# A change to a kernel

A Trainium2 kernel in Tile for eight cores. Each change is traced through the code before it is run; then its result is given, and at the end why.

## The inputs

From the reference program:

~~~python
kernel_name = 'mk_recurrent_d1_jaxref_r4_74a9dc'
~~~

The reference program's inputs, by name, type and shape, before any split over the cores:

~~~text
L0_attn_x: bfloat16 [8, 512, 256]
L0_attn_Wq: bfloat16 [256, 256]
L0_attn_bq: bfloat16 [256]
L0_attn_Wdown: bfloat16 [256, 64]
L0_attn_bdown: bfloat16 [64]
L0_attn_Wup: bfloat16 [64, 512]
L0_attn_bup: bfloat16 [512]
L0_attn_Wout: bfloat16 [256, 256]
L0_attn_bout: bfloat16 [256]
L0_ffn_W_qkv: bfloat16 [256, 768]
L0_ffn_b_qkv: bfloat16 [768]
L0_ffn_W_gate: bfloat16 [256, 8]
L0_ffn_b_gate: bfloat16 [8]
L0_ffn_W_experts: bfloat16 [8, 256, 256]
L0_ffn_b_experts: bfloat16 [8, 256]
~~~

## The kernel

This version passes the check below.

~~~python
import ml_dtypes
import numpy as np
import concourse.bass as bass
import concourse.tile as tile
from concourse import mybir
from concourse.libnrt import (
    PhysicalAddress,
    get_dma_mask_from_physical,
    logical_to_physical_core_id,
)
_N_CORES = 8
F32 = mybir.dt.float32
BF16 = mybir.dt.bfloat16
ACTF = mybir.ActivationFunctionType
ALU = mybir.AluOpType
AX = mybir.AxisListType
ENG = mybir.EngineType
T, D, H, HD, E, DL = 512, 256, 16, 16, 8, 64
NT = T // 128
NG = 4
def input_shard_spec():
    return {"L0_attn_x": (("core_a", "core_b", "hbm"), None, None)}
def _view(t, off, dims):
    b = t[:] if not isinstance(t, bass.AP) else t
    return bass.AP(b.tensor, b.offset + off, [b.ap[0], *[list(d) for d in dims]])
def _route(arm):
    base = arm.logical - arm.logical % 8
    phys = lambda r: logical_to_physical_core_id(base + r, arm.node_id_4, trn_type="TRN2")
    dst = phys(0)
    masks = [get_dma_mask_from_physical(phys(r), dst) for r in range(8)]
    return arm.logical % 8, masks, PhysicalAddress.from_phys(dst, node_id=arm.node_id_4)
def kernel(tc: tile.TileContext, ins: dict, outs: list) -> None:
    nc = tc.nc
    ins = {k: v[tuple(slice(None) for _ in v.shape)] for k, v in ins.items()}
    x_in = ins["L0_attn_x"][0]
    out = outs[0][:, :, :]
    ident_d = nc.inline_tensor(np.eye(128, dtype=np.float32).astype(ml_dtypes.bfloat16), name="ident_c")
    ind_d = nc.inline_tensor(np.repeat(np.eye(8, dtype=np.float32), 16, axis=0).astype(ml_dtypes.bfloat16), name="ind_c")
    with (
        tc.tile_pool(name="const", bufs=1) as cp,
        tc.tile_pool(name="work", bufs=2) as wp,
        tc.tile_pool(name="pp", bufs=4) as pp,
        tc.tile_pool(name="sc", bufs=2, space=bass.MemoryType.PSUM) as scp,
        tc.tile_pool(name="acc", bufs=1, space=bass.MemoryType.PSUM) as accp,
        tc.tile_pool(name="misc", bufs=3, space=bass.MemoryType.PSUM) as mp,
        tc.tile_pool(name="dram", bufs=1, space=bass.MemoryType.DRAM) as dp,
    ):
        recv = cp.tile([128, 8, NT, D], BF16, name="recv")
        with tc.collective(
            replica_groups=[list(range(8))], shared_outs=[recv[:]], sems=NT
        ) as cc:
            _body(tc, nc, ins, x_in, out, ident_d, ind_d, cp, wp, pp, scp, accp, mp, dp, recv, cc)
def _body(tc, nc, ins, x_in, out, ident_d, ind_d, cp, wp, pp, scp, accp, mp, dp, recv, cc):
    x_sb = cp.tile([128, NT, D], BF16, name="x_sb")
    xv = x_in.rearrange("(t p) d -> p t d", p=128)
    nc.sync.dma_start(out=x_sb[:, 0:2, :], in_=xv[:, 0:2, :])
    nc.scalar.dma_start(out=x_sb[:, 2:4, :], in_=xv[:, 2:4, :])
    wqkv = cp.tile([128, 2, 3 * D], BF16, name="wqkv")
    wqv = ins["L0_ffn_W_qkv"].rearrange("(k p) c -> p k c", p=128)
    nc.sync.dma_start(out=wqkv[:, 0, :], in_=wqv[:, 0, :])
    nc.scalar.dma_start(out=wqkv[:, 1, :], in_=wqv[:, 1, :])
    ident = cp.tile([128, 128], BF16, name="ident")
    nc.gpsimd.dma_start(out=ident[:], in_=ident_d[:, :])
    bqkv = cp.tile([1, 3 * D], BF16, name="bqkv")
    nc.scalar.dma_start(out=bqkv[:], in_=ins["L0_ffn_b_qkv"].unsqueeze(0))
    wg = cp.tile([128, 2, E], BF16, name="wg")
    nc.sync.dma_start(out=wg[:], in_=ins["L0_ffn_W_gate"].rearrange("(k p) c -> p k c", p=128))
    bg = cp.tile([128, E], BF16, name="bg")
    nc.sync.dma_start(out=bg[:], in_=ins["L0_ffn_b_gate"].unsqueeze(0).broadcast_to([128, E]))
    wdn = cp.tile([128, 2, DL], BF16, name="wdn")
    nc.sync.dma_start(out=wdn[:], in_=ins["L0_attn_Wdown"].rearrange("(k p) c -> p k c", p=128))
    bdn = cp.tile([1, DL], BF16, name="bdn")
    nc.sync.dma_start(out=bdn[:], in_=ins["L0_attn_bdown"].unsqueeze(0))
    wup = cp.tile([128, 2 * D], BF16, name="wup")
    nc.gpsimd.memset(wup[:], 0.0)
    nc.sync.dma_start(out=wup[0:DL, :], in_=ins["L0_attn_Wup"][:, :])
    nc.sync.dma_start(out=wup[DL:DL + 1, :], in_=ins["L0_attn_bup"].unsqueeze(0))
    wq = cp.tile([128, 2, D], BF16, name="wq")
    nc.sync.dma_start(out=wq[:], in_=ins["L0_attn_Wq"].rearrange("(k p) c -> p k c", p=128))
    bqb = cp.tile([128, D], BF16, name="bqb")
    nc.sync.dma_start(out=bqb[:], in_=ins["L0_attn_bq"].unsqueeze(0).broadcast_to([128, D]))
    we = cp.tile([128, 2, E, D], BF16, name="we")
    for k in range(2):
        nc.sync.dma_start(
            out=we[:, k, :, :],
            in_=ins["L0_ffn_W_experts"][:, k * 128:(k + 1) * 128, :].rearrange("e p f -> p e f"),
        )
    be = cp.tile([128, D], BF16, name="be")
    nc.gpsimd.memset(be[:], 0.0)
    nc.sync.dma_start(out=be[0:E, :], in_=ins["L0_ffn_b_experts"][:, :])
    nc.sync.dma_start(out=be[32:33, :], in_=ins["L0_ffn_b_qkv"][2 * D:3 * D].unsqueeze(0))
    wo = cp.tile([128, 2, D], BF16, name="wo")
    nc.sync.dma_start(out=wo[:], in_=ins["L0_attn_Wout"].rearrange("(k p) c -> p k c", p=128))
    bo = cp.tile([128, D], BF16, name="bo")
    nc.sync.dma_start(out=bo[:], in_=ins["L0_attn_bout"].unsqueeze(0).broadcast_to([128, D]))
    ones = cp.tile([1, 1], BF16, name="ones")
    nc.vector.memset(ones[:], 1.0)
    eps = cp.tile([128, 1], F32, name="eps")
    nc.vector.memset(eps[:], 1e-5)
    kbd = [cp.tile([128, T // 16, 128], BF16, name=f"kbd{i}") for i in range(2)]
    vbd = [cp.tile([128, T // 16, 128], BF16, name=f"vbd{i}") for i in range(2)]
    for i in range(2):
        nc.vector.memset(kbd[i][:], 0.0)
    ind = cp.tile([128, 8], BF16, name="ind")
    nc.gpsimd.dma_start(out=ind[:], in_=ind_d[:, :])
    latT = cp.tile([128, T], BF16, name="latT")
    nc.gpsimd.memset(latT[DL:128, :], 0.0)
    nc.gpsimd.memset(latT[DL:DL + 1, :], 1.0)
    vF = cp.tile([128, NT, H, HD + 1], BF16, name="vF")
    nc.gpsimd.memset(vF[:, :, :, HD:HD + 1], 1.0)
    cT = cp.tile([128, T], BF16, name="cT")
    nc.gpsimd.memset(cT[:], 0.0)
    nc.gpsimd.memset(cT[32:33, :], 1.0)
    io = cp.tile([128, E], F32, name="io")
    for e in range(E):
        nc.gpsimd.memset(io[:, e:e + 1], float(e))
    for i in range(2):
        nc.gpsimd.memset(vbd[i][:], 0.0)
    warm = cp.tile([128, 512], BF16, name="warm")
    nc.vector.memset(warm[:], 0.0)
    wps = mp.tile([128, 512], F32, name="wps", tag="misc")
    for _ in range(14):
        nc.tensor.matmul(wps[:], lhsT=warm[:, 0:128], rhs=warm[:], start=True, stop=True)
    st = cp.tile([128, NT, 6], F32, name="st")
    mv = cp.tile([128, NT, 2], F32, name="mv")
    sd = cp.tile([128, NT], F32, name="sd")
    rstd = cp.tile([128, NT], F32, name="rstd")
    xn = cp.tile([128, NT, D], BF16, name="xn")
    xnT = cp.tile([128, 2, T], BF16, name="xnT")
    nc.scalar.activation(out=sd[:, 0:1], in_=eps[:], func=ACTF.Sqrt)
    for hf in range(2):
        h2 = slice(2 * hf, 2 * hf + 2)
        for t in (2 * hf, 2 * hf + 1):
            nc.vector.bn_stats(out=st[:, t, :], in_=x_sb[:, t, :])
            nc.vector.bn_aggr(out=mv[:, t, :], in_=st[:, t, :])
        nc.scalar.activation(out=sd[:, h2], in_=mv[:, h2, 1], func=ACTF.Sqrt, bias=eps[:, 0:1])
    edum = cp.tile([128, 1], F32, name="edum")
    nc.scalar.activation(out=edum[:], in_=sd[:, 3:4], func=ACTF.Exp, scale=0.0)
    for hf in range(2):
        h2 = slice(2 * hf, 2 * hf + 2)
        nc.vector.reciprocal(out=rstd[:, h2], in_=sd[:, h2])
        pt = scp.tile([128, 2, 2 * T], BF16, name="pt", tag="sc")
        for t in (2 * hf, 2 * hf + 1):
            nc.vector.tensor_scalar(
                out=xn[:, t, :], in0=x_sb[:, t, :], scalar1=mv[:, t, 0:1], scalar2=rstd[:, t:t + 1],
                op0=ALU.subtract, op1=ALU.mult,
            )
            for k in range(2):
                nc.tensor.transpose(
                    out=pt[:, k, (t % 2) * 128:(t % 2 + 1) * 128], in_=xn[:, t, k * 128:(k + 1) * 128],
                    identity=ident[:]
                )
        nc.vector.tensor_copy(out=xnT[:, :, hf * 256:hf * 256 + 256], in_=pt[:, :, 0:256])
    def cols(g, i):
        b, o = divmod(g, 2)
        s = i * D + 128 * b + 16 * o
        return slice(s, s + 128)
    def head(g, j):
        b, o = divmod(g, 2)
        return 8 * b + 2 * j + o
    pbq = mp.tile([128, 512], F32, name="pbq", tag="misc")
    for g in range(NG):
        for i in range(2):
            nc.tensor.matmul(pbq[:, 2 * g + i:2 * g + i + 1], lhsT=bqkv[0:1, cols(g, i)], rhs=ones[0:1, 0:1],
                             start=True, stop=True)
    nc.tensor.matmul(pbq[0:DL, 8:9], lhsT=bdn[0:1, :], rhs=ones[0:1, 0:1], start=True, stop=True)
    bF = cp.tile([128, 2 * NG], F32, name="bF")
    nc.vector.tensor_copy(out=bF[:], in_=pbq[:, 0:8])
    bd = cp.tile([DL, 1], F32, name="bd")
    nc.vector.tensor_copy(out=bd[:], in_=pbq[0:DL, 8:9])
    qkF = [cp.tile([128, 2, T], BF16, name=f"qkF{g}") for g in range(NG)]
    def projF(g, n=1):
        w = T // n
        for hf in range(n):
            cs = slice(hf * w, hf * w + w)
            for i in range(2):
                ps = mp.tile([128, 512], F32, name="ps", tag="misc")
                for k in range(2):
                    nc.tensor.matmul(ps[:, 0:w], lhsT=wqkv[:, k, cols(g, i)], rhs=xnT[:, k, cs],
                                     start=(k == 0), stop=(k == 1))
                bias = bF[:, 2 * g + i:2 * g + i + 1]
                if i == 1:
                    nc.scalar.activation(out=qkF[g][:, i, cs], in_=ps[:, 0:w], func=ACTF.Identity, bias=bias)
                else:
                    nc.vector.tensor_scalar(out=qkF[g][:, i, cs], in0=ps[:, 0:w], scalar1=bias, scalar2=None,
                                            op0=ALU.add)
    def projVF(t2):
        ps = mp.tile([128, 512], F32, name="ps", tag="misc")
        for t in (2 * t2, 2 * t2 + 1):
            for k in range(2):
                nc.tensor.matmul(
                    ps[:, (t % 2) * D:(t % 2 + 1) * D], lhsT=xnT[:, k, t * 128:(t + 1) * 128],
                    rhs=wqkv[:, k, 2 * D:3 * D], start=(k == 0), stop=(k == 1),
                )
        nc.vector.tensor_copy(
            out=vF[:, 2 * t2:2 * t2 + 2, :, 0:HD], in_=ps[:].rearrange("p (t h d) -> p t h d", t=2, h=H)
        )
    moe_sb = cp.tile([128, NT, D], F32, name="moe_sb")
    s_sb = cp.tile([128, NT, D], F32, name="s_sb")
    acc = {}
    def scores(c, g, js, sc):
        for kt in range(NT):
            for i, j in enumerate(js):
                r = slice(32 * j, 32 * j + 16)
                nc.tensor.matmul(
                    sc[:, i, kt * 128:(kt + 1) * 128], lhsT=qkF[g][r, 1, kt * 128:(kt + 1) * 128],
                    rhs=qkF[g][r, 0, c * 128:(c + 1) * 128], start=True, stop=True,
                )
    def pvmul(c, g, js, p):
        if c not in acc:
            acc[c] = [accp.tile([128, H, HD + 1], F32, name="accF", tag="acc"), 0]
        a = acc[c][0]
        for i, j in enumerate(js):
            h = head(g, j)
            for kt in range(NT):
                nc.tensor.matmul(a[:, h, :], lhsT=p[:, i, kt * 128:(kt + 1) * 128], rhs=vF[:, kt, h, :],
                                 start=(kt == 0), stop=(kt == NT - 1))
            acc[c][1] += 1
        if acc[c][1] == H:
            fin(c)
    def fin(c):
        a = acc[c][0]
        rec = wp.tile([128, H], F32, name="recF")
        nc.vector.reciprocal(out=rec[:], in_=a[:, :, HD])
        z = wp.tile([128, D], F32, name="z")
        nc.vector.tensor_tensor(out=z[:].rearrange("p (h d) -> p h d", h=H), in0=a[:, :, 0:HD],
                                in1=rec[:].unsqueeze(2).broadcast_to([128, H, HD]), op=ALU.mult)
        nc.vector.tensor_tensor(out=z[:], in0=z[:], in1=moe_sb[:, c, :], op=ALU.add)
        th = wp.tile([128, D], F32, name="th")
        nc.scalar.activation(out=th[:], in_=z[:], func=ACTF.Tanh, scale=0.5)
        u = wp.tile([128, D], F32, name="u")
        nc.vector.tensor_tensor(out=u[:], in0=z[:], in1=s_sb[:, c, :], op=ALU.mult)
        w = wp.tile([128, D], F32, name="w")
        nc.vector.scalar_tensor_tensor(out=w[:], in0=th[:], scalar=1.0, in1=u[:], op0=ALU.add, op1=ALU.mult)
        y = cp.tile([128, D], BF16, name=f"y{c}")
        nc.vector.tensor_tensor(out=y[:], in0=w[:], in1=x_sb[:, c, :], op=ALU.add)
        send(c, y)
    def send(c, y):
        for arm in tc.SwitchCoreId([ENG.Pool]):
            rank, masks, dst = _route(arm)
            cc.remote_dma(
                recv[:, rank, c, :], y[:], remote_sem=cc.sems[c], pid=dst.pnc, routing_id=dst.rid,
                dma_engine_mask=masks[rank],
            )
    def store(c):
        ov = out.rearrange("r (c p) d -> c p r d", p=128)
        for arm in tc.SwitchCoreId([ENG.Pool, ENG.SP]):
            rank, masks, dst = _route(arm)
            if rank == 0:
                cc.wait_inc(cc.sems[c], sum(m.bit_count() for m in masks), acquire=[recv[:, :, c, :]])
                nc.sync.dma_start(out=ov[c], in_=recv[:, :, c, :])
    NB = T // 8
    bo2 = cp.tile([128, D], F32, name="bo2")
    nc.gpsimd.tensor_scalar(out=bo2[:], in0=bo[:], scalar1=0.5, scalar2=None, op0=ALU.mult)
    qd = cp.tile([128, NT, HD, H], BF16, name="qd")
    kd = cp.tile([128, NT, HD, H], BF16, name="kd")
    vn = cp.tile([128, NT, H, HD], BF16, name="vn")
    qD = dp.tile([T, D], BF16, name="qD")
    kD = dp.tile([T, D], BF16, name="kD")
    vD = dp.tile([T, D], BF16, name="vD")
    oD = dp.tile([T, D], BF16, name="oD")
    dD = dp.tile([T, H], F32, name="dD")
    qx = [cp.tile([128, NB // 2, H], BF16, name=f"qx{i}") for i in range(2)]
    def lat(hf):
        cs = slice(hf * 256, hf * 256 + 256)
        pl = mp.tile([128, 512], F32, name="pl", tag="misc")
        for k in range(2):
            nc.tensor.matmul(pl[0:DL, 0:256], lhsT=wdn[:, k, :], rhs=xnT[:, k, cs], start=(k == 0), stop=(k == 1))
        nc.vector.tensor_scalar(out=latT[0:DL, cs], in0=pl[0:DL, 0:256], scalar1=bd[:, 0:1], scalar2=None, op0=ALU.add)
    def L_proj(t):
        ts_ = slice(t * 128, (t + 1) * 128)
        pk = mp.tile([128, 512], F32, name="pk", tag="misc")
        nc.tensor.matmul(pk[:], lhsT=latT[:, ts_], rhs=wup[:], start=True, stop=True)
        pkv = pk[:].rearrange("p (g d) -> p g d", g=H)
        nc.vector.tensor_copy(out=kd[:, t, :, :], in_=pkv[:, :, 0:16].rearrange("p g d -> p d g"))
        nc.vector.tensor_copy(out=vn[:, t, :, :], in_=pkv[:, :, 16:32])
        pq = mp.tile([128, 512], F32, name="pq", tag="misc")
        for k in range(2):
            nc.tensor.matmul(pq[:, 0:D], lhsT=xnT[:, k, ts_], rhs=wq[:, k, :], start=(k == 0), stop=(k == 1))
        nc.vector.tensor_tensor(
            out=qd[:, t, :, :], in0=pq[:, 0:D].rearrange("p (h d) -> p d h", h=H),
            in1=bqb[:].rearrange("p (h d) -> p d h", h=H), op=ALU.add,
        )
    def L_shuffle(hf):
        rows, tt = slice(hf * 256, hf * 256 + 256), slice(2 * hf, 2 * hf + 2)
        n = slice(hf * (NB // 2), (hf + 1) * (NB // 2))
        for sb, dr in ((kd, kD), (qd, qD), (vn, vD)):
            nc.sync.dma_start(out=dr[rows, :].rearrange("(t p) c -> p t c", p=128),
                              in_=sb[:, tt, :, :].rearrange("p t a b -> p t (a b)"))
        for eng, dr, bd_ in ((nc.sync, kD, kbd), (nc.gpsimd, vD, vbd)):
            src = dr[rows, :].rearrange("(n t) (d g) -> t d n g", t=8, d=16)
            for t8 in range(8):
                eng.dma_start(out=bd_[hf][16 * t8:16 * t8 + 16, :, 16 * t8:16 * t8 + 16], in_=src[t8])
            if dr is kD:
                nc.sync.dma_start(out=qx[hf][:], in_=qD[rows, :].rearrange("(n t) (d h) -> (t d) n h", t=8, d=16))
    et, dn = {}, {}
    def L_scores(hf):
        ps = mp.tile([128, NB // 2, H], F32, name="psS", tag="misc")
        for n in range(NB // 2):
            nc.tensor.matmul(ps[:, n, :], lhsT=kbd[hf][:, n, :], rhs=qx[hf][:, n, :], start=True, stop=True)
        et[hf] = wp.tile([128, NB // 2, H], BF16, name="et")
        nc.scalar.activation(out=et[hf][:], in_=ps[:], func=ACTF.Exp, scale=0.25)
    def L_pv(hf):
        rows = slice(hf * 256, hf * 256 + 256)
        tt = slice(2 * hf, 2 * hf + 2)
        pd = mp.tile([128, NB // 2, H], F32, name="psD", tag="misc")
        nc.tensor.matmul(pd[0:8].rearrange("p n h -> p (n h)"), lhsT=ind[:], rhs=et[hf][:].rearrange("p n h -> p (n h)"),
                         start=True, stop=True)
        dS = wp.tile([8, NB // 2, H], F32, name="dS")
        nc.vector.tensor_copy(out=dS[:], in_=pd[0:8])
        nc.sync.dma_start(out=dD[rows, :].rearrange("(n t) h -> t n h", t=8), in_=dS[:])
        po = mp.tile([128, NB // 2, H], F32, name="psO", tag="misc")
        for n in range(NB // 2):
            nc.tensor.matmul(po[:, n, :], lhsT=vbd[hf][:, n, :], rhs=et[hf][:, n, :], start=True, stop=True)
        oS = wp.tile([128, NB // 2, H], BF16, name="oS")
        nc.vector.tensor_copy(out=oS[:], in_=po[:])
        nc.sync.dma_start(out=oD[rows, :].rearrange("(n t) (d h) -> (t d) n h", t=8, d=16), in_=oS[:])
        dt_ = wp.tile([128, 2, H], F32, name="dt")
        nc.sync.dma_start(out=dt_[:], in_=dD[rows, :].rearrange("(t p) h -> p t h", p=128))
        ot = wp.tile([128, 2, HD, H], BF16, name="ot")
        nc.sync.dma_start(out=ot[:].rearrange("p t d h -> p t (d h)"), in_=oD[rows, :].rearrange("(t p) c -> p t c", p=128))
        dn[hf] = [dt_, ot]
    def L_out(hf):
        dt_, ot = dn[hf]
        rc = wp.tile([128, 2, H], F32, name="rcL")
        nc.vector.reciprocal(out=rc[:], in_=dt_[:])
        o = wp.tile([128, 2, H, HD], BF16, name="oL")
        for i in range(2):
            t = 2 * hf + i
            nc.vector.tensor_tensor(out=o[:, i, :, :].rearrange("p h d -> p d h"), in0=ot[:, i, :, :],
                                    in1=rc[:, i, :].unsqueeze(1).broadcast_to([128, HD, H]), op=ALU.mult)
            po = mp.tile([128, 2, 512], BF16, name="po", tag="misc")
            for k in range(2):
                nc.tensor.transpose(out=po[:, k, 0:128], in_=_view(o, i * D + k * 128, [[1, 128]]), identity=ident[:])
            oT = wp.tile([128, 2, 128], BF16, name="oT")
            nc.vector.tensor_copy(out=oT[:], in_=po[:, :, 0:128])
            pso = mp.tile([128, 512], F32, name="pso", tag="misc")
            for k in range(2):
                nc.tensor.matmul(pso[:, 0:D], lhsT=oT[:, k, :], rhs=wo[:, k, :], start=(k == 0), stop=(k == 1))
            nc.vector.scalar_tensor_tensor(out=s_sb[:, t, :], in0=pso[:, 0:D], scalar=0.5, in1=bo2[:],
                                           op0=ALU.mult, op1=ALU.add)
    def gating():
        pg = mp.tile([128, 512], F32, name="pg", tag="misc")
        for t in range(NT):
            for k in range(2):
                nc.tensor.matmul(pg[:, t * E:(t + 1) * E], lhsT=xnT[:, k, t * 128:(t + 1) * 128],
                                 rhs=wg[:, k, :], start=(k == 0), stop=(k == 1))
        lg = cp.tile([128, NT, E], F32, name="lg")
        nc.vector.tensor_tensor(
            out=lg[:], in0=pg[:, 0:NT * E].rearrange("p (t e) -> p t e", t=NT),
            in1=bg[:].unsqueeze(1).broadcast_to([128, NT, E]), op=ALU.add,
        )
        m8 = cp.tile([128, NT, E], F32, name="m8")
        i8 = cp.tile([128, NT, E], mybir.dt.uint32, name="i8")
        for t in range(NT):
            nc.vector.max(out=m8[:, t, :], in_=lg[:, t, :])
            nc.vector.max_index(out=i8[:, t, :], in_max=m8[:, t, :], in_values=lg[:, t, :])
        idx = cp.tile([128, NT, 2], F32, name="idx")
        nc.vector.tensor_copy(out=idx[:], in_=i8[:, :, 0:2])
        dl = cp.tile([128, NT, E], F32, name="dl")
        nc.vector.tensor_tensor(out=dl[:], in0=lg[:], in1=m8[:, :, 0:1].broadcast_to([128, NT, E]), op=ALU.subtract)
        eg = cp.tile([128, NT, E], F32, name="eg")
        nc.scalar.activation(out=eg[:], in_=dl[:], func=ACTF.Exp)
        sg = cp.tile([128, NT], F32, name="sg")
        nc.vector.tensor_reduce(out=sg[:], in_=eg[:], axis=AX.X, op=ALU.add)
        rg = cp.tile([128, NT], F32, name="rg")
        nc.vector.reciprocal(out=rg[:], in_=sg[:])
        mk = cp.tile([128, NT, 2, E], F32, name="mk")
        iob = io[:].unsqueeze(1).broadcast_to([128, NT, E])
        for i in range(2):
            nc.vector.tensor_tensor(out=mk[:, :, i, :], in0=iob, in1=idx[:, :, i:i + 1].broadcast_to([128, NT, E]),
                                    op=ALU.is_equal)
        nc.vector.tensor_tensor(out=mk[:, :, 0, :], in0=mk[:, :, 0, :], in1=mk[:, :, 1, :], op=ALU.add)
        nc.vector.tensor_tensor(out=eg[:], in0=eg[:], in1=rg[:].unsqueeze(2).broadcast_to([128, NT, E]), op=ALU.mult)
        cb = cp.tile([128, NT, E], BF16, name="cb")
        nc.vector.tensor_tensor(out=cb[:], in0=eg[:], in1=mk[:, :, 0, :], op=ALU.mult)
        pc = mp.tile([128, 1024], BF16, name="pc", tag="misc")
        for t in range(NT):
            nc.tensor.transpose(out=pc[0:E, t * 128:(t + 1) * 128], in_=cb[:, t, :], identity=ident[:])
        nc.vector.tensor_copy(out=cT[0:E, :], in_=pc[0:E, 0:T])
        cd = dp.tile([E, T], BF16, name="cd")
        nc.sync.dma_start(out=cd[:], in_=cT[0:E, :])
        cbc = cp.tile([128, E, T], BF16, name="cbc")
        nc.sync.dma_start(out=cbc[:], in_=cd[:].unsqueeze(0).broadcast_to([128, E, T]))
        return cT, cbc
    st_moe = {}
    def moe_xs(e0):
        cT, cbc = st_moe["c"]
        if e0 == 0:
            st_moe["xs"] = cp.tile([128, E, 2, T], BF16, name="xs")
        xs = st_moe["xs"]
        for e in (e0, e0 + 1):
            nc.vector.tensor_tensor(
                out=xs[:, e, :, :], in0=xnT[:], in1=cbc[:, e, :].unsqueeze(1).broadcast_to([128, 2, T]), op=ALU.mult
            )
    def moe_mm(t):
        cT, xs = st_moe["c"][0], st_moe["xs"]
        pm = mp.tile([128, 512], F32, name="pm", tag="misc")
        ts_ = slice(t * 128, (t + 1) * 128)
        nc.tensor.matmul(pm[:, 0:D], lhsT=cT[:, ts_], rhs=be[:], start=True, stop=False)
        for e in range(E):
            for k in range(2):
                nc.tensor.matmul(pm[:, 0:D], lhsT=xs[:, e, k, ts_], rhs=we[:, k, e, :],
                                 start=False, stop=(e == E - 1 and k == 1))
        nc.vector.tensor_copy(out=moe_sb[:, t, :], in_=pm[:, 0:D])
    def gate():
        st_moe["c"] = gating()
    tasks = {}
    def at(i, *fns):
        tasks.setdefault(i, []).extend(fns)
    at(0, lambda: projF(1), lambda: projVF(0), lambda: projVF(1))
    at(1, lambda: projF(2), lambda: L_proj(2), lambda: L_proj(3), lambda: L_shuffle(1))
    at(2, lambda: projF(3))
    for i in range(4):
        at(3 + i, lambda i=i: moe_xs(2 * i))
    for t in range(NT):
        at(7 + t, lambda t=t: moe_mm(t))
    at(7, lambda: L_scores(0), lambda: L_pv(0), lambda: L_out(0))
    at(12, lambda: L_scores(1), lambda: L_pv(1), lambda: L_out(1))
    at(17, lambda: store(0))
    at(22, lambda: store(1))
    at(28, lambda: store(2))
    projF(0, 2)
    lat(0)
    L_proj(0)
    L_proj(1)
    L_shuffle(0)
    lat(1)
    gate()
    groups = [(c, g, js) for c in range(NT) for g in range(NG) for js in ((0, 1), (2, 3))]
    prev = []
    for gi, (c, g, js) in enumerate(groups):
        sc = scp.tile([128, 2, T], F32, name="scores", tag="sc")
        scores(c, g, js, sc)
        p = pp.tile([128, 2, T], BF16, name="p")
        nc.scalar.activation(out=p[:], in_=sc[:], func=ACTF.Exp, scale=0.25)
        prev.append((c, g, js, p))
        for fn in tasks.get(gi, ()):
            fn()
        if len(prev) > 1:
            pvmul(*prev.pop(0))
    while prev:
        pvmul(*prev.pop(0))
    store(3)
~~~

## The check

Each version is built for the chip and then run in the instruction-level simulator with its race detector on. The run must end, and the outputs must be finite and agree with the reference within bounds. A version can fail by a data race, a semaphore race, a deadlock, NaN or inf, wrong values, a read of memory that it has not written, or a refusal by the build. The simulator fills memory that was never written with NaN and refuses most reads of bytes that still belong to an earlier tile. Tile gives a tile its slot at its first write; tiles of one tag take their slots in the order in which the code first writes them, while other ready work may be reordered; a deadlock over slots is found when the kernel is built.

## Change 1, to the kernel above

~~~diff
--- before.py
+++ after.py
@@ -55,12 +55,12 @@
     xv = x_in.rearrange("(t p) d -> p t d", p=128)
     nc.sync.dma_start(out=x_sb[:, 0:2, :], in_=xv[:, 0:2, :])
     nc.scalar.dma_start(out=x_sb[:, 2:4, :], in_=xv[:, 2:4, :])
+    ident = cp.tile([128, 128], BF16, name="ident")
+    nc.sync.dma_start(out=ident[:], in_=ident_d[:, :])
     wqkv = cp.tile([128, 2, 3 * D], BF16, name="wqkv")
     wqv = ins["L0_ffn_W_qkv"].rearrange("(k p) c -> p k c", p=128)
     nc.sync.dma_start(out=wqkv[:, 0, :], in_=wqv[:, 0, :])
     nc.scalar.dma_start(out=wqkv[:, 1, :], in_=wqv[:, 1, :])
-    ident = cp.tile([128, 128], BF16, name="ident")
-    nc.gpsimd.dma_start(out=ident[:], in_=ident_d[:, :])
     bqkv = cp.tile([1, 3 * D], BF16, name="bqkv")
     nc.scalar.dma_start(out=bqkv[:], in_=ins["L0_ffn_b_qkv"].unsqueeze(0))
     wg = cp.tile([128, 2, E], BF16, name="wg")
@@ -99,8 +99,9 @@
     nc.vector.memset(eps[:], 1e-5)
     kbd = [cp.tile([128, T // 16, 128], BF16, name=f"kbd{i}") for i in range(2)]
     vbd = [cp.tile([128, T // 16, 128], BF16, name=f"vbd{i}") for i in range(2)]
-    for i in range(2):
-        nc.vector.memset(kbd[i][:], 0.0)
+    warm = cp.tile([128, 512], BF16, name="warm")
+    nc.vector.memset(warm[:], 0.0)
+    nc.vector.memset(kbd[0][:], 0.0)
     ind = cp.tile([128, 8], BF16, name="ind")
     nc.gpsimd.dma_start(out=ind[:], in_=ind_d[:, :])
     latT = cp.tile([128, T], BF16, name="latT")
@@ -114,10 +115,8 @@
     io = cp.tile([128, E], F32, name="io")
     for e in range(E):
         nc.gpsimd.memset(io[:, e:e + 1], float(e))
-    for i in range(2):
-        nc.gpsimd.memset(vbd[i][:], 0.0)
-    warm = cp.tile([128, 512], BF16, name="warm")
-    nc.vector.memset(warm[:], 0.0)
+    for z in (vbd[0], kbd[1], vbd[1]):
+        nc.gpsimd.memset(z[:], 0.0)
     wps = mp.tile([128, 512], F32, name="wps", tag="misc")
     for _ in range(14):
         nc.tensor.matmul(wps[:], lhsT=warm[:, 0:128], rhs=warm[:], start=True, stop=True)
@@ -272,8 +271,8 @@
         pk = mp.tile([128, 512], F32, name="pk", tag="misc")
         nc.tensor.matmul(pk[:], lhsT=latT[:, ts_], rhs=wup[:], start=True, stop=True)
         pkv = pk[:].rearrange("p (g d) -> p g d", g=H)
-        nc.vector.tensor_copy(out=kd[:, t, :, :], in_=pkv[:, :, 0:16].rearrange("p g d -> p d g"))
-        nc.vector.tensor_copy(out=vn[:, t, :, :], in_=pkv[:, :, 16:32])
+        nc.scalar.copy(out=kd[:, t, :, :], in_=pkv[:, :, 0:16].rearrange("p g d -> p d g"))
+        nc.scalar.copy(out=vn[:, t, :, :], in_=pkv[:, :, 16:32])
         pq = mp.tile([128, 512], F32, name="pq", tag="misc")
         for k in range(2):
             nc.tensor.matmul(pq[:, 0:D], lhsT=xnT[:, k, ts_], rhs=wq[:, k, :], start=(k == 0), stop=(k == 1))
@@ -368,12 +367,12 @@
         mk = cp.tile([128, NT, 2, E], F32, name="mk")
         iob = io[:].unsqueeze(1).broadcast_to([128, NT, E])
         for i in range(2):
-            nc.vector.tensor_tensor(out=mk[:, :, i, :], in0=iob, in1=idx[:, :, i:i + 1].broadcast_to([128, NT, E]),
+            nc.gpsimd.tensor_tensor(out=mk[:, :, i, :], in0=iob, in1=idx[:, :, i:i + 1].broadcast_to([128, NT, E]),
                                     op=ALU.is_equal)
-        nc.vector.tensor_tensor(out=mk[:, :, 0, :], in0=mk[:, :, 0, :], in1=mk[:, :, 1, :], op=ALU.add)
-        nc.vector.tensor_tensor(out=eg[:], in0=eg[:], in1=rg[:].unsqueeze(2).broadcast_to([128, NT, E]), op=ALU.mult)
+        nc.gpsimd.tensor_tensor(out=mk[:, :, 0, :], in0=mk[:, :, 0, :], in1=mk[:, :, 1, :], op=ALU.add)
+        nc.gpsimd.tensor_tensor(out=eg[:], in0=eg[:], in1=rg[:].unsqueeze(2).broadcast_to([128, NT, E]), op=ALU.mult)
         cb = cp.tile([128, NT, E], BF16, name="cb")
-        nc.vector.tensor_tensor(out=cb[:], in0=eg[:], in1=mk[:, :, 0, :], op=ALU.mult)
+        nc.gpsimd.tensor_tensor(out=cb[:], in0=eg[:], in1=mk[:, :, 0, :], op=ALU.mult)
         pc = mp.tile([128, 1024], BF16, name="pc", tag="misc")
         for t in range(NT):
             nc.tensor.transpose(out=pc[0:E, t * 128:(t + 1) * 128], in_=cb[:, t, :], identity=ident[:])
@@ -409,8 +408,8 @@
     def at(i, *fns):
         tasks.setdefault(i, []).extend(fns)
     at(0, lambda: projF(1), lambda: projVF(0), lambda: projVF(1))
-    at(1, lambda: projF(2), lambda: L_proj(2), lambda: L_proj(3), lambda: L_shuffle(1))
-    at(2, lambda: projF(3))
+    at(1, lambda: projF(2), gate)
+    at(2, lambda: projF(3), lambda: L_proj(2), lambda: L_proj(3), lambda: L_shuffle(1))
     for i in range(4):
         at(3 + i, lambda i=i: moe_xs(2 * i))
     for t in range(NT):
@@ -426,7 +425,6 @@
     L_proj(1)
     L_shuffle(0)
     lat(1)
-    gate()
     groups = [(c, g, js) for c in range(NT) for g in range(NG) for js in ((0, 1), (2, 3))]
     prev = []
     for gi, (c, g, js) in enumerate(groups):
~~~

### Trace

1. The hunks in order.
 - The `ident` load goes from the Pool queue to the SP queue and now stands before the `wqkv` loads.
 - `warm` and its memset move ahead of `kbd`, and only `kbd[0]` is cleared on Vector.
 - `kbd[1]` joins `vbd[0]` and `vbd[1]` in a Pool memset loop over the name `z`, and the old `warm` lines go away.
 - `L_proj`: the copies of `pk` into `kd[:, t]` and `vn[:, t]` go from Vector to Scalar, with tag `misc` as source.
 - `gating`: two `is_equal`, one add and two mults go to Pool, touching `mk`, `eg`, `cb`, `io`, `idx` and `rg`.
 - Tasks: `gate` runs at group 1 after `projF(2)`; `L_proj(2)`, `L_proj(3)` and `L_shuffle(1)` move to group 2 after `projF(3)`.
 - The direct call `gate()` before the loop is removed.

2. Does the `ident` load fit a hardware queue? `ident_d` is built with `.astype(ml_dtypes.bfloat16)` and `ident` is BF16, so there is no cast. The Trainium skill's DMA page ties casts and accumulation to the Pool queue; this is a plain copy. The first reader is the transpose of `xn` into `pt`, traced later, and Tile places the wait on the load. That closes it.

3. Are all bytes of the block-diagonal buffers cleared before use? `kbd[0]` has `nc.vector.memset(kbd[0][:], 0.0)`. The loop `for z in (vbd[0], kbd[1], vbd[1])` gives three trips, and each covers [128, 32, 128] in full. Four buffers exist and four are cleared. The writers are the `L_shuffle` DMAs: for t8=0 partitions 0-15 and columns 0-15, for t8=7 partitions 112-127 and columns 112-127. They are traced after the memsets, so the overlap is ordered as write after write, across Pool and SP for `kbd[1]` as well. A late SP DMA waits on the Pool memset, and the Pool memset waits on nothing that SP produces later. No gap is left.

4. Does the name `z` collide? In `_body` it is a local that holds `vbd[1]` after the loop. `fin` assigns its own `z = wp.tile(...)`, which makes it local there. No other closure reads an outer `z`. `warm` is now defined before the 14 matmuls that use it, and its clear covers all 512 columns.

5. Are the Scalar copies legal? The source `pk` is fp32 PSUM, one full bank of 512 values. `pkv[:, :, 0:16].rearrange("p g d -> p d g")` has free shape [16 d, 16 g] with steps 1 and 32. `kd[:, t, :, :]` is [HD, H] = [16, 16], BF16, in SBUF. For `vn`, `pkv[:, :, 16:32]` is [16 h, 16 d], matching [H, HD]. The skill's PSUM page lets ScalarE read PSUM at any dtype, and the narrow-write warning concerns outputs in PSUM, while these outputs lie in SBUF. Two engines on one bank: both readers of `pk` are now Scalar, and the next tile in that slot is written only after their release. Copy is filler in every activation set, so the Exp set need not be left for it. This closes on `out=kd[:, t, :, :]` being SBUF.

6. Are the Pool operands legal? GpSimd cannot access PSUM, so each operand needs placing. `io`, `idx`, `mk`, `eg`, `rg` and `cb` are all `cp.tile`, hence SBUF. The one PSUM read, `pg` into `lg`, stays on Vector, and so does `pc` into `cT[0:E, :]`. Shapes: `iob` is [128,4,8], `idx[:, :, i:i+1]` broadcasts to [128,4,8], and `mk[:, :, i, :]` is [128,4,8]. `rg[:].unsqueeze(2)` broadcasts likewise. The output `cb` is BF16 from fp32 inputs, an elementwise rounding as before on Vector. The Trainium skill lists elementwise tensor_tensor on GPSIMD but does not say which ALU operators it accepts, so a refusal of `is_equal` remains a small doubt.

7. Are the Pool results ordered? `mk[:, :, 0, :]` is written by the i=0 compare, read and rewritten in place by the add, then read by the mult into `cb`. All operands of every op start at partition 0, so each core reads only partitions that it wrote itself, and Tile tracks the overlaps as well. `eg` comes from Scalar Exp, is read by the Vector reduce into `sg`, and is then overwritten on Pool by the mult with `rg`. That mult needs `rg`, which follows from `sg`, so the overwrite comes after the reduce. `cb` feeds four PE transposes. The chain holds.

8. Does anything read the gating results before group 1? `moe_xs(0)` sits at group 3 and reads `st_moe["c"]`; trips 3 to 6 build `xs`. `moe_mm(0)` is at group 7. `gate` is passed as the function itself, is defined above `tasks`, and the loop runs `fn()` with no arguments. Exactly one call remains, so the `cp` tiles `lg` to `cbc` are created once. `cT` has rows 8 to 31 zero and row 32 one from its memsets; rows 0 to 7 come from `pc`.

9. Does the delay of `L_proj(2)` and `L_proj(3)` starve a reader? `lat(1)` still runs before the loop, filling `latT[0:DL, 256:512]`. `L_shuffle(1)` follows both projections in the same task list at group 2 and reads `kd`, `qd` and `vn` for t=2,3. `L_scores(1)` is at group 12. `projF(3)` at group 2 precedes its first reader, group 6 (g=3). `fin(0)` is met when group 7 is popped during group 8, after `moe_mm(0)` and `L_out(0)` at group 7; `fin(2)` comes at group 24, after `L_out(1)` at 12.

10. Can the `misc` slots lock? PSUM is 4 banks for `sc`, 1 for `acc` and 3 for `misc`, unchanged. At group 1 the order is two `ps`, then `pg`, then `pc`. `pg` is freed by the `lg` add, and no `misc` tile sits between it and `pc`. `pc` waits on `cb`, whose Pool chain needs `lg`, `m8`, `idx`, `eg`, `rg` and `io`, none of which needs a later `misc` tile. At group 2 two `ps` take freed slots, then `pk`, `pq`, `pk`, `pq`, each freed by its Scalar or Vector reader.
 Can Pool block the chain? Before it on that queue stand memsets and the `vD` DMAs of `L_shuffle(0)`, which depend on `L_proj(0)` and `L_proj(1)`, both traced earlier. The Scalar Exp for `eg` depends on `dl` alone. Every dependency points back in trace order, so no cycle forms.

11. The send and store semaphores are untouched: `cc.sems[c]` and the `wait_inc` counts stay, and no task at 17, 22 or 28 moved.

12. Weighing: no certain fault was found. The riskiest new access is the in-place Pool work on `eg` and `mk` fed across engines; it is closed by `nc.vector.reciprocal(out=rg[:], in_=sg[:])`, which makes the `eg` overwrite follow the reduce, and by the SBUF placement of every operand. The residual risk is a build check on the Pool compare. The forecast is a pass.

Verdict before the run: it passes the check (chance of passing: 90 in 100).

### Result

The version was refused by the build.

~~~text
AssertionError: tensor_tensor on nc.gpsimd: is_equal with in0 dt.float32, in1 dt.float32 and out dt.float32 has no Pool-engine datapath: with a floating-point out the Pool engine runs only pow, or add, subtract and mult on floating-point inputs (neuron-cc: NCC_IBIR766 "the Pool engine only supports pow/add/subtract/mult for float TensorTensor", or NCC_IXCG966 / NCC_IXCG083 when in0 is a 32- or 64-bit integer); use nc.vector.tensor_tensor
~~~

## Trying a fix

Steps 6 and 12 of the trace left this open as a doubt over `is_equal`. The message settles it: the compare into `mk[:, :, i, :]` on `nc.gpsimd` has float32 `in0` (`iob`), `in1` (`idx`) and out, and Pool runs only pow, add, subtract and mult with a floating-point out. The repair returns that compare to Vector.

~~~diff
--- before.py
+++ after.py
@@ -368,5 +368,5 @@
         iob = io[:].unsqueeze(1).broadcast_to([128, NT, E])
         for i in range(2):
-            nc.gpsimd.tensor_tensor(out=mk[:, :, i, :], in0=iob, in1=idx[:, :, i:i + 1].broadcast_to([128, NT, E]),
+            nc.vector.tensor_tensor(out=mk[:, :, i, :], in0=iob, in1=idx[:, :, i:i + 1].broadcast_to([128, NT, E]),
                                     op=ALU.is_equal)
         nc.gpsimd.tensor_tensor(out=mk[:, :, 0, :], in0=mk[:, :, 0, :], in1=mk[:, :, 1, :], op=ALU.add)
~~~

The two compares run on Vector as in the passing kernel. The other four Pool operations that the change touched are one add and two mults on float32 inputs, which the message allows; `cb` is a BF16 out, still floating-point. Vector writes `mk` and Pool then adds in place, so Tile adds one wait across engines, with no cycle. No space or bank count changes. A second refusal hidden behind the first, perhaps over the Scalar copies or broadcast operands, is the small risk left. Chance of passing: 90 in 100.

The patched version passed the check.

The run confirms that the compare was the only refusal, and that Pool takes the add and the two mults; it was not a run on a chip. The forecast's "other four Pool operations" is a miscount: "one add and two mults" make three. The patch cures the fault for the check, and gives up only the compares on Pool. No other line needs mending. No hunk was tested alone.

## Why change 1 failed

The rule comes from the builder's message: on Pool, the ALU operator and the dtypes decide together whether a `tensor_tensor` exists, apart from where its operands lie. The add and the two mults have F32 inputs and F32 or BF16 outputs, which the rule allows, so they can stay moved. Before change 1 the comparison stood on `nc.vector`, and that engine choice was its protection.

On a chip. The build refuses this version, so no program exists and nothing reaches a chip.

The trace in hindsight. Step 6 went wrong in its weighing. It closed placement and shapes but left the operator open, and its "small doubt" about `is_equal` named the exact fault. Step 12 kept it only as "a build check on the Pool compare" and still forecast a pass, closing the Pool work on "the SBUF placement of every operand".

The printed code showed an operator of a different kind from its three neighbours: a comparison, against add and mult. The Trainium skill's GPSIMD page names elementwise add, mul and max and an exact integer add. A comparison on all-F32 operands lies outside those named cases and deserved a much larger share of the forecast.

Step 1 had counted "two `is_equal`, one add and two mults", yet apart from that one doubt step 6 treated the five alike as ordinary elementwise work. Step 10's list of earlier Pool work leaves out the `ind` load and the `bo2` scaling, which depend on nothing traced later, so its conclusion does not change. Steps 7 and 10 reason about the order of a chain that was never built; the run bears out the order only for the patched version, where the compares are on Vector.

To carry over. When a `tensor_tensor` moves from Vector to Pool, check its ALU operator together with its dtypes, apart from placement and shape: by the builder's message, a floating-point output allows only `pow`, or add, subtract and mult on floating-point inputs, so a `tensor_tensor` with a float `is_equal` must stay on Vector.
